# A change to a kernel

A Trainium2 kernel in raw Bass for eight cores. Each change is traced through the code before it is run; then its result is given, and at the end why.

## The inputs

From the reference program:

~~~python
kernel_name = 'mk_seq_postln_d2_jaxref_r8_5c4605'
~~~

The reference program's inputs, by name, type and shape, before any split over the cores:

~~~text
L0_attn_x: float32 [4, 1024, 128]
L0_attn_in_proj_w: float32 [4, 384, 128]
L0_attn_in_proj_b: float32 [4, 384]
L0_attn_out_proj_w: float32 [4, 128, 128]
L0_attn_out_proj_b: float32 [4, 128]
L0_attn_ffn1_w: float32 [4, 512, 128]
L0_attn_ffn1_b: float32 [4, 512]
L0_attn_ffn2_w: float32 [4, 128, 512]
L0_attn_ffn2_b: float32 [4, 128]
L0_attn_ln1_w: float32 [4, 128]
L0_attn_ln1_b: float32 [4, 128]
L0_attn_ln2_w: float32 [4, 128]
L0_attn_ln2_b: float32 [4, 128]
L0_attn_final_w: float32 [128]
L0_attn_final_b: float32 [128]
L0_ffn_w1_w: float32 [512, 128]
L0_ffn_w1_s: float32 [512]
L0_ffn_w2_w: float32 [512, 128]
L0_ffn_w2_s: float32 [512]
L0_ffn_h1_w: float32 [512, 512]
L0_ffn_h1_s: float32 [512]
L0_ffn_h2_w: float32 [512, 512]
L0_ffn_h2_s: float32 [512]
L0_ffn_w3_w: float32 [128, 512]
L0_ffn_w3_s: float32 [128]
L1_attn_Wq: float32 [128, 128]
L1_attn_bq: float32 [128]
L1_attn_Wk: float32 [128, 128]
L1_attn_bk: float32 [128]
L1_attn_Wv: float32 [128, 128]
L1_attn_bv: float32 [128]
L1_attn_Wp: float32 [128, 128]
L1_attn_bp: float32 [128]
L1_attn_lambda_q1: float32 [8, 1, 8]
L1_attn_lambda_k1: float32 [8, 1, 8]
L1_attn_lambda_q2: float32 [8, 1, 8]
L1_attn_lambda_k2: float32 [8, 1, 8]
L1_ffn_switch_w: float32 [128, 8]
L1_ffn_switch_b: float32 [8]
L1_ffn_w1: float32 [8, 128, 512]
L1_ffn_b1: float32 [8, 512]
L1_ffn_w2: float32 [8, 512, 128]
L1_ffn_b2: float32 [8, 128]
~~~

## The kernel

This version passes the check below. Parts that the changes do not touch are left out, as marked.

~~~python
import concourse.bass as bass
from concourse import mybir
from contextlib import ExitStack
import numpy as np
F32 = mybir.dt.float32
BF16 = mybir.dt.bfloat16
ALU = mybir.AluOpType
ACT = mybir.ActivationFunctionType
AX = mybir.AxisListType
CORES = 8
P = 128
B, T, D = 4, 1024, 128
LAYERS = 4
HEADS, HD = 16, 8
PAIRS = HEADS // 2
TEAM = 4
TEAMS = HEADS // TEAM
FF = 512
FT = FF // P
EXPERTS = 8
QT = T // P
HALF = T // 2
HT = HALF // P
# ... lines 24 to 26 left out
BLOCK_TILES = ((0, 4), (4, 2), (6, 2))
NBLK = len(BLOCK_TILES)
HROWS = 64
# ... lines 30 to 39 stand in the diff
N_COLS = B1 + FT
BV, BO, B2 = 0, 1, 2
# ... lines 42 to 44 left out
CAUSAL, DIFFERENTIAL = 0, 1
# ... lines 46 to 49 left out
CHAIN_TILES = ((0, 4), (4, 2))
# ... lines 51 to 56 left out
def act_cost(cols):
    return 0.11 + cols * 0.00083
def dve_cost(cols):
    return 0.09 + cols / 960
def pool_cost(cols):
    return 0.12 + cols * 0.0022
# ... lines 63 to 72 left out
        self.index, self.kind, self.layer, self.blk, self.team = index, kind, layer, blk, team
        self.causal = kind == CAUSAL
        self.tile0, self.nt, self.W = tile0, nt, nt * P
        self.keys = tile0 + nt if self.causal else QT
        self.first_diag = tile0 if self.causal else QT
        self.st0, self.pv0 = st0, pv0
# ... lines 79 to 90 left out
        self.at = {(h, j): (i, col) for i, b in enumerate(self.st) for col, h, j, _, _ in b}
        self.banks = []
        by_half = []
        for half in range(2):
# ... lines 95 to 129 left out
        (_, (r, h, kb, m, ends)), (_, other) = b
        return other == (r, h + 2, kb, m, ends)
def make_units():
    blocks = [(CAUSAL, l, i, t0, nt) for l in range(LAYERS) for i, (t0, nt) in enumerate(BLOCK_TILES)]
    blocks += [(DIFFERENTIAL, 1, b, b * HT // 2, HT // 2) for b in range(2)]
    units, st0, pv0 = [], 0, 0
    for kind, layer, blk, tile0, nt in blocks:
        for team in range(TEAMS):
# ... lines 138 to 143 left out
        self.index, self.blk, (self.tile0, self.nt) = index, blk, BLOCK_TILES[blk]
        self.W = self.nt * P
        self.ffn, self.project, self.final = ffn, project, final
        self.chain = CHAIN_OF[blk]
        self.base = CHAIN_TILES[self.chain][0]
        self.own = slice(self.base, self.base + self.nt)
        self.tiles = slice(self.tile0, self.tile0 + self.nt)
        self.cols = slice(self.tile0 * P, (self.tile0 + self.nt) * P)
        mine = [a for a in earlier if a.chain == self.chain]
        self.prev = mine[-1] if mine else None
        self.projected = sum(a.project is not None for a in mine)
        self.norms = (["first"] if ffn is not None else []) + ["second"] + (["third"] if final else [])
def make_sides():
    sides = []
    for blk in range(NBLK):
        sides.append(Side(len(sides), blk, None, 0, False, sides))
    for l in range(LAYERS):
        for blk in range(NBLK):
            sides.append(Side(len(sides), blk, l, l + 1 if l + 1 < LAYERS else None, l + 1 == LAYERS, sides))
    return sides
class Plan:
    ENGINES = ("PE", "ACT", "DVE", "POOL", "SP")
    def __init__(self):
        self.tasks, self.followers, self.order, self.bank, self.lodger = {}, {}, {}, {}, {}
        self.totals, self.totals_at, self.start = {}, {}, {}
        self.sequence = {"score": [], "turned": []}
    def add(self, engine, task, cost, after=(), rank=5, signals=(), takes=False, frees=None, half=None, at=0.0,
            lands=0.0, table=None, mode="full"):
        assert task not in self.tasks, task
        self.tasks[task] = dict(engine=engine, cost=cost, missing=len(set(after)), rank=(rank, len(self.tasks)),
                                signals=(signals,) if isinstance(signals, str) else signals, takes=takes, frees=frees,
                                half=half, ready=at, lands=lands, table=table, mode=mode)
        if half is not None:
            self.sequence[task[0]].append(len(self.tasks) - 1)
        self.followers.setdefault(task, [])
        for other in set(after):
            self.followers.setdefault(other, []).append(task)
# ... lines 181 to 185 left out
        self.order = {e: [] for e in self.ENGINES}
# ... lines 187 to 290 left out
    def next_fill(self, can, free):
# ... lines 292 to 302 left out
        def half(t):
# ... lines 304 to 306 left out
        fewest = sorted(may, key=lambda w: self.open[w])
        for what in fewest:
# ... lines 309 to 314 stand in the diff
    of_block = {}
    for u in units:
        of_block.setdefault((u.kind, u.layer, u.blk), []).append(u)
    into = {(a.project, a.blk): a for a in sides if a.project is not None}
# ... lines 319 to 321 left out
    def norm(who, which, nt, after, rank=1, spread=True):
# ... lines 323 to 332 left out
    def item(task, cost, after, freed_by, rank=0):
        add("PE", task, cost, after, rank, signals=("full",), takes=True)
        plan.empties[freed_by] = task
    plan.empties = {}
    for a in sides:
        k, c, nt, W = a.index, a.chain, a.nt, a.W
# ... lines 339 to 345 stand in the diff
            add("ACT", ("copy", k, "turn"), act_cost(W), [("turn", k)], 0, signals=("emptied",), frees=("turn", k))
            was = []
            if a.prev and a.prev.ffn is not None:
                was = [("scale2", a.prev.index)] if a.prev.final else [("add", a.prev.index, "ffn2")]
# ... lines 350 to 360 left out
            for t in range(nt):
                add("PE", ("ffn2", k, t), 1.08, [("gelu", k)] + ([("ffn2", k, t - 1)] if t else []), 0,
                    signals=("full",) if t == nt - 1 else (), takes=t == 0)
# ... lines 364 to 372 stand in the diff
            l = a.project
# ... lines 374 to 413 stand in the diff
            price = dve_cost(cols) + (0.1 * (len(b) - 1) if not u.uniform(i) else 0)
            add("DVE", ("maxima", n, i), price, [("score", n, i)], 5, signals=("ring_free",), frees=("score", n, i))
# ... lines 416 to 418 left out
            signals=("max_step", "max_ready"))
# ... lines 420 to 426 stand in the diff
            add("PE", ("turned", n, i), 0.012 + u.seen(i) / 2400 + 0.08 * masked, [("max_rows", n)], 9, signals=("st_full",),
# ... lines 428 to 432 left out
        for i, (js, after) in enumerate(u.groups):
            needs = [("exp", n, after - 1)]
# ... lines 435 to 456 left out
    end = [("exp", last_causal, len(units[last_causal].st) - 1)]
    for h in range(2):
        finals = [a.index for a in sides if a.final and (a.blk == 0) == (h == 0)]
        normed = [("norm", k, "third", t) for k in finals for t in range(sides[k].nt)]
# ... lines 461 to 468 stand in the diff
            pv = [("values", last_causal, len(units[last_causal].groups) - 1)]
# ... lines 470 to 483 left out
        for t in range(HT):
            add("DVE", ("t_norm", h, t), 0.34, [("t_root", h)], 1, signals=("t_xhat",))
# ... lines 486 to 503 stand in the diff
    add("ACT", ("pq1",), act_cost(HALF) + 0.04, [("pq_out", 1)], 0, signals=("pq1",))
# ... lines 505 to 531 stand in the diff
          diff_w, diff_wp, lambdas, switch_w, switch_b, moe_w1, moe_b1, moe_w2, moe_b2,
          ident_in, identb_in, eye_in, later_in, q_extra, k_extra, out):
    ctx = ExitStack()
    with ctx:
        def sb(name, shape, dt=F32):
            return ctx.enter_context(nc.sbuf_tensor(name, shape, dt))
        ident = sb("ident", [P, P])
        identb = sb("identb", [P, P], BF16)
        eye = sb("eye", [P, HROWS], BF16)
        later = sb("later", [P, 2, 2, P], BF16)
        zeros = sb("zeros", [P, P])
# ... lines 543 to 545 left out
        own = sb("own", [P, 2])
# ... lines 547 to 561 left out
        lam = sb("lam", [P, 4, HEADS // 2, HD])
# ... lines 563 to 581 left out
        q32s, k32s = ([sb(f"{x}32_{c}", [P, n * P]) for c, (_, n) in enumerate(CHAIN_TILES)] for x in "qk")
        q_parts, k_parts = ([sb(f"{x}_part{c}", [P, 3, n * P], BF16) for c, (_, n) in enumerate(CHAIN_TILES)] for x in "qk")
        q32, k32, q_part, k_part = q32s[0], k32s[0], q_parts[0], k_parts[0]
        k_buf = sb("k_buf", [P, 2, PAIRS, T], BF16)
        hidden = k_buf[:].rearrange("p l a t -> p (l a t)").bitcast(F32)
        hidA = hidden[:, 0:FT * T].rearrange("p (f t) -> p f t", f=FT)
        q_bufs = [sb(f"q_buf{i}", [P, PAIRS, nt * P], BF16) for i, (_, nt) in enumerate(BLOCK_TILES)]
        diff_bufs = [q_bufs[0][:].rearrange("p a t -> p (a t)")[:, b * PAIRS * HALF // 2:(b + 1) * PAIRS * HALF // 2]
                     .rearrange("p (a t) -> p a t", a=PAIRS) for b in range(2)]
# ... lines 591 to 599 left out
        maxT = sb("maxT", [8 * TEAM, 2, P], BF16)
# ... lines 601 to 607 left out
        gate = sb("gate", [P, HT, EXPERTS])
# ... lines 609 to 616 stand in the diff
            a.wait_ge(turned, 4 * (h + 1))
            nc.scalar.activation(dst[:, h * HALF:(h + 1) * HALF], bank(b0 + h), ACT.Identity).then_inc(signal, 1)
# ... lines 619 to 629 left out
        def lambda_mean(v):
# ... lines 631 to 635 left out
                                    ALU.subtract).then_inc(S0["lambda_step"], 1)
# ... lines 637 to 653 stand in the diff
                     + "".join(f" loaded{e}" for e in range(EXPERTS)))
        units, sides = make_units(), make_sides()
# ... lines 656 to 659 left out
        into = {(a.project, a.blk): a for a in sides if a.project is not None}
        causal_units = [u for u in units if u.causal]
        last = causal_units[-1]
        last_of = {(u.kind, u.layer, u.blk): u for u in units}
        ALL_EXPS = last.st0 + len(last.st)
        ALL_VALUES = last.pv0 + len(last.groups)
        def norm_begin(v, s, src, tiles, norms=0, at=0):
# ... lines 667 to 674 left out
        def norm_end(v, s, src, dst, tiles, norms=0, at=0):
# ... lines 676 to 685 left out
                .then_inc(s["rstd"], 1)
# ... lines 687 to 709 stand in the diff
                   for l in range(LAYERS)]
        LATE = [(tw1[:], tern_w1), (tw2[:], tern_w2), (th1[:], tern_h1), (th2[:], tern_h2), (tw3[:], tern_w3),
# ... lines 712 to 730 stand in the diff
            for v_aug in v_augs:
                nc.gpsimd.memset(v_aug[:, :, :, HD:HD + 1], 1.0).then_inc(S0["memset"], 1)
# ... lines 733 to 738 left out
        def emptied(item):
# ... lines 740 to 742 left out
        def queries_of(u):
            return q_bufs[u.blk] if u.causal else diff_bufs[u.blk]
# ... lines 745 to 748 left out
        def tern_cols(h):
            return slice(h * HALF, (h + 1) * HALF)
        def tern_tiles(h):
            return slice(h * HT, (h + 1) * HT)
        def weights_landed(e, l):
            e.wait_ge(S0[f"weights{l}"], 16 * len(WEIGHTS[l]))
            if l == 0:
                e.wait_ge(S0["qkv0"], 16 * len(QKV0))
        with nc.Block() as block:
            @block.sync
            def _(sp):
                def x0(k):
# ... lines 761 to 821 stand in the diff
                    else:
                        done = [(("h1", "h2")[(e - LAYERS) // 2], 1, FT - 1)]
                    sp.wait_ge(C["full"], max(value("full", task) for task in done))
                    for dst, src in ((ew1[e], moe_w1[e]), (ew2[e], moe_w2[e])):
# ... lines 826 to 839 stand in the diff
                    u = units[n]
# ... lines 841 to 899 left out
                    nc.gpsimd.tensor_tensor(full[:, 0:a.W], full[:, 0:a.W], part[:, 0, 0:a.W], ALU.subtract).then_inc(C["rest0"], 1)
# ... lines 901 to 904 left out
                    nc.gpsimd.tensor_tensor(part[:, 2, 0:a.W], full[:, 0:a.W], part[:, 1, 0:a.W], ALU.subtract).then_inc(C["part30"], 1)
# ... lines 906 to 909 left out
                does = {"split": split, "normalise": normalise, "bias": bias, "bias2": bias2, "sum": sum_, "root": root, "rest": rest,
# ... lines 911 to 918 left out
            def _(pe):
                def into_bank(item):
                    if plan.lodger[item]:
                        pe.wait_ge(*emptied(plan.lodger[item]))
# ... lines 923 to 941 stand in the diff
                        col, (r, head, kb, m, _) = u.banks[i][step]
# ... lines 943 to 950 left out
                def turned_scores(u, i, step, begins, ends):
                    b, places = bank_of(("turned", u.index, i)), u.diagonals("turned", i)
# ... lines 953 to 1043 left out
                def ffn2(k, t):
                    a = sides[k]
                    dst = bank_of(("ffn2", k, 0)) if t else into_bank(("ffn2", k, 0))
                    pe.wait_ge(C["gelu"], value("gelu", ("gelu", k)))
# ... lines 1048 to 1051 left out
                        mm.then_inc(C["full"], 1)
                def turn2(k):
# ... lines 1054 to 1060 stand in the diff
                    def run(k):
                        a = sides[k]
                        dst = into_bank(("qk"[o], k))
                        if a.project == 0:
                            pe.wait_ge(S0["qkv0"], 16 * len(QKV0))
                        else:
                            weights_landed(pe, a.project)
                        pe.wait_ge(C["emptied"], value("emptied", ("copy", k, "turn2")))
# ... lines 1069 to 1143 left out
            def _(e):
                def copy(k, name):
# ... lines 1146 to 1160 left out
                    nc.scalar.activation(dst, src, ACT.Identity, bias=bias_, scale=scale_).then_inc(C["emptied"], 1)
                def gelu(k):
                    a = sides[k]
                    e.wait_ge(C["emptied"], max(value("emptied", ("copy", k, f)) for f in range(FT)))
                    hid = hids[a.chain][:, :, 0:a.W]
                    nc.scalar.activation(hid, hid, ACT.Gelu).then_inc(C["gelu"], 1)
                def k_out(k):
                    a = sides[k]
# ... lines 1169 to 1183 stand in the diff
                        e.wait_ge(C["emptied"], value("emptied", ("k_out", k)))
                    nc.scalar.activation(part[:, 0, 0:a.W], full[:, 0:a.W], ACT.Identity).then_inc(C["part1"], 1)
                def part2(k, x_):
# ... lines 1187 to 1191 left out
                def exp(n, i):
# ... lines 1193 to 1211 left out
                def silu(h, f):
                    e.wait_ge(C["full"], value("full", ("gate", h, f)))
                    nc.scalar.activation(hidA[:, f, tern_cols(h)], bank_of(("gate", h, f)), ACT.Silu,
                                         scale=tcols[:, S_W1 + f:S_W1 + f + 1]).then_inc(N["silu"], 1)
                def tern_gelu(what, dst, col, signal):
                    def run(h, f):
                        e.wait_ge(C["full"], value("full", (what, h, f)))
                        nc.scalar.activation(dst[:, f, tern_cols(h)], bank_of((what, h, f)), ACT.Gelu,
                                             scale=tcols[:, col + f:col + f + 1]).then_inc(signal, 1)
                    return run
# ... lines 1222 to 1230 stand in the diff
                def pk2(h):
                    e.wait_ge(R["pk_rest"], value("pk_rest", ("pk_rest", h)))
                    nc.scalar.activation(k_part[:, 1, :], k32[:, :], ACT.Identity).then_inc(R["pk2"], 1)
                def pq1():
                    e.wait_ge(R["q_step"], 1)
                    nc.scalar.activation(q_part[:, 0, :], q32[:, :], ACT.Identity).then_inc(R["pq1"], 1)
                def pq2():
# ... lines 1238 to 1252 left out
            def _(v):
# ... lines 1254 to 1276 left out
                        .then_inc(A["max_found"], 1)
                def max_out(n):
# ... lines 1279 to 1285 stand in the diff
                    u = units[n]
                    v.wait_ge(A["ring_full"], value("ring_full", ("turn_out", n)))
                    if n >= 2:
                        v.wait_ge(A["normed"], value("normed", ("normalise", n - 2)))
                    src = bank_of(("turn_out", n))[:, 0:u.W].rearrange("p (t h c) -> p t h c", t=u.nt, h=TEAM)
                    nc.vector.tensor_copy(o_sum[:, n % 2, 0:u.nt], src[:, :, :, 0:HD + 1]).then_inc(A["ring_free"], 1)
# ... lines 1292 to 1295 left out
                def add(k, name):
                    a = sides[k]
                    item = ("proj", k) if name == "proj" else ("ffn2", k, 0)
                    ready = "bias" if name == "proj" else "bias2"
                    v.wait_ge(C[ready], value(ready, (ready, k)))
                    v.wait_ge(C["full"], value("full", item if name == "proj" else ("ffn2", k, a.nt - 1)))
                    nc.vector.tensor_tensor(x[:, a.tiles, :], xb[:, a.own, :], tokens(bank_of(item)[:, 0:a.W]), ALU.add)\
                        .then_inc(C["added"], 1)
# ... lines 1304 to 1371 left out
                    nc.vector.tensor_tensor(full[:, :], full[:, :], part[:, 0, :], ALU.subtract).then_inc(C["rest1"], 1)
# ... lines 1373 to 1375 left out
                    nc.vector.tensor_tensor(part[:, 2, :], full[:, :], part[:, 1, :], ALU.subtract).then_inc(C["part31"], 1)
# ... lines 1377 to 1411 left out
                    nc.vector.scalar_tensor_tensor(out=k32[:, :], in0=bank_of(("pk", h)), scalar=tcols[:, T_BK:T_BK + 1],
                                                   in1=k_part[:, 0, :], op0=ALU.add, op1=ALU.subtract).then_inc(R["pk_rest"], 1)
                def pk3(h):
                    v.wait_ge(R["pk2"], value("pk2", ("pk2", h)))
                    nc.vector.tensor_tensor(k_part[:, 2, :], k32[:, :], k_part[:, 1, :], ALU.subtract).then_inc(R["pk3"], 1)
# ... lines 1417 to 1429 left out
                    nc.vector.tensor_tensor(q32[:, :], q32[:, :], q_part[:, 0, :], ALU.subtract).then_inc(R["pq_rest"], 1)
                def pq3():
                    v.wait_ge(R["pq2"], 1)
                    nc.vector.tensor_tensor(q_part[:, 2, :], q32[:, :], q_part[:, 1, :], ALU.subtract).then_inc(R["pq3"], 1)
# ... lines 1434 to 1442 left out
                    nc.vector.tensor_scalar(x_own[:, :, :], x[:, 0:HT, :], own[:, 0:1], None, ALU.mult).then_inc(R["own_step"], 1)
# ... lines 1444 to 1579 left out
def kernel(**inputs):
# ... lines 1581 to 1589 left out
    def spread(v):
# ... lines 1591 to 1597 stand in the diff
        columns(a("ln1_w")[i]), columns(a("ln1_b")[i]), columns(a("ln2_w")[i]), columns(a("ln2_b")[i]),
# ... lines 1599 to 1606 left out
    pos = np.arange(T)
    ident = np.eye(P, dtype=np.float32)
    at = np.arange(P)
    eye = np.eye(HROWS, dtype=np.float32)[at % HROWS].astype(bf16)
    masked = np.where(at[:, None] > at[None, :], MASKED, 0.0)
# ... lines 1612 to 1629 stand in the diff
        "x": x_tiles[0], "own": spread(halves[0]),
# ... lines 1631 to 1662 left out
~~~

## The check

Each version is built for the chip and then run in the instruction-level simulator with its race detector on. The run must end, and the outputs must be finite and agree with the reference within bounds. A version can fail by a data race, a semaphore race, a deadlock, NaN or inf, wrong values, a read of memory that it has not written, or a refusal by the build. The simulator fills memory that was never written with NaN and refuses most reads of bytes that still belong to an earlier tile.

## Change 1, to the kernel above

~~~diff
--- before.py
+++ after.py
@@ -30,10 +30,10 @@
 Q_PARTS = (0, 0, 0, 1, 2, 1)
 K_PARTS = (1, 2, 0, 0, 0, 1)
 PART_BLOCKS = len(Q_PARTS)
-PART_ROWS = PART_BLOCKS * HD
-MAX_ROW = PART_ROWS + 6
-EXTRA_ROWS = HROWS - PART_ROWS
+PARTS = 3
 ROW_BLOCKS = HROWS // HD
+EXTRA_BLOCKS = ROW_BLOCKS - PART_BLOCKS
+MAX_ROW, MAX_STEP = PART_BLOCKS, HROWS // 2
 MASKED = -1e30
 LOWEST = -3e38
 LN1_W, LN1_B, LN2_W, LN2_B, BQ, BK, B1 = 0, 1, 2, 3, 4, 5, 6
@@ -309,6 +309,9 @@
             if free >= 2 and len(may[what]) > 1 and half(may[what][0]) != half(may[what][1]):
                 return may[what][:2]
         return may[fewest[0]][:1]
+LATE_COUNTS = {"weights0": 3, "k_extra1": 2, "weights1": 6, "lambdas": 1, "later": 12, "weights2": 6, "weights3": 6}
+def late(name):
+    return [("late", name, i) for i in range(LATE_COUNTS[name])]
 def make_plan(units, sides):
     plan = Plan()
     add = plan.add
@@ -339,7 +342,7 @@
         behind = [("v", a.prev.index)] if a.prev and a.prev.project is not None else []
         if a.ffn is not None:
             l, team = a.ffn, of_block[CAUSAL, a.ffn, a.blk]
-            weights = [("late", f"weights{l}")]
+            weights = late(f"weights{l}")
             before = into[l, a.blk].index if l == 0 else out_of[l - 1, a.blk].index
             x_ready = [("stats", before, "second", t) for t in range(nt)] if l == 0 else [("add", before, "ffn2")]
             item(("turn", k), 0.22 * nt, [("normalise", u.index) for u in team] + behind, ("copy", k, "turn"))
@@ -364,9 +367,9 @@
             add("DVE", ("add", k, "ffn2"), dve_cost(W) + 0.03, [("ffn2", k, nt - 1), ("bias2", k)], 1, signals=("added",),
                 frees=("ffn2", k, 0))
         if a.final:
-            add("SP", ("x0", k), 0.1, [("copy", k, "turn")], 3, lands=2.5)
+            add("SP", ("x0", k), 0.47, [("copy", k, "turn")], 3, lands=2.5)
             add("DVE", ("scale", k), dve_cost(W), norm(k, "second", nt, [("add", k, "ffn2")]), 1, signals=("scaled",))
-            add("POOL", ("sum", k), pool_cost(W), [("x0", k), ("add", k, "ffn2"), ("late", "later")], 3, signals=("sum",))
+            add("POOL", ("sum", k), pool_cost(W), [("x0", k), ("add", k, "ffn2")] + late("later"), 3, signals=("sum",))
             add("DVE", ("scale2", k), dve_cost(W), [("scale", k), ("sum", k)], 1, signals=("scaled",))
             norm(k, "third", nt, [("scale2", k)])
         if a.project is not None:
@@ -374,40 +377,41 @@
             here = [("add", k, "ffn2")] if a.ffn is not None else []
             at = 0.0
             if l == 0:
-                at = (4.0, 7.0, 7.0)[a.blk]
+                at = (3.7, 6.8, 6.8)[a.blk]
                 add("SP", ("landed", k), 0.0, (), 0, at=at)
                 here = [("landed", k)] + ([("turn2", a.prev.index)] if a.prev else [])
-            weights = [("late", f"weights{l}")] if l else [("landed", 0)]
+            weights = late(f"weights{l}") if l else [("landed", 0)]
             item(("turn2", k), 0.22 * nt, norm(k, "second", nt, here) + weights + (behind if a.ffn is None else []), ("copy", k, "turn2"))
             add("ACT", ("copy", k, "turn2"), act_cost(W) + 0.17, [("turn2", k)], 0, signals=("emptied",), frees=("turn2", k))
             item(("q", k), f32_cost(W), [("copy", k, "turn2")], ("q_out", k))
             item(("k", k), f32_cost(W), [("copy", k, "turn2")], ("k_out", k))
             item(("v", k), 0.27 * nt, [("copy", k, "turn2")], ("v_out", k))
-            done = [("write", a.prev.index, 2), ("part3", a.prev.index, "q"), ("part3", a.prev.index, "k")] \
-                if a.prev and a.prev.project is not None else []
+            behind2 = a.prev is not None and a.prev.project is not None
+            done = [("part3", a.prev.index, "q"), ("part3", a.prev.index, "k")] if behind2 else []
+            moved = [("load", a.prev.index, part) for part in range(3)] if behind2 else []
             add("DVE", ("q_out", k), dve_cost(W) + 0.1, [("q", k)] + done, 1, signals=("added",), frees=("q", k))
             add("ACT", ("k_out", k), act_cost(W) + 0.09, [("k", k)] + done, 0, signals=("emptied",), frees=("k", k))
             old = [("values", u.index, len(u.groups) - 1) for u in of_block[CAUSAL, l - 2, NBLK - 1][-1:]] if l > 1 else []
             add("DVE", ("v_out", k), dve_cost(W) + 0.03, [("v", k)] + old, 2, signals=("added",), frees=("v", k))
             splits = "DVE" if k == 0 else "POOL"
             for x in "qk":
-                add("ACT", ("part1", k, x), act_cost(W) + 0.04, [(x + "_out", k)] + done, 0, signals=("part1",))
+                add("ACT", ("part1", k, x), act_cost(W) + 0.04, [(x + "_out", k)] + moved, 0, signals=("part1",))
                 add(splits, ("rest", k, x), pool_cost(W) if k else dve_cost(W), [("part1", k, x)], 1, signals=(f"rest{int(k == 0)}",))
                 add("ACT", ("part2", k, x), act_cost(W) + 0.04, [("rest", k, x)], 0, signals=("part2",))
                 add(splits, ("part3", k, x), pool_cost(W) if k else dve_cost(W), [("part2", k, x)], 1, signals=(f"part3{int(k == 0)}",))
+            exps = [("exp", u.index, len(u.st) - 1) for u in of_block[CAUSAL, l - 1, a.blk][-1:]] if l else []
             for part in range(3):
-                add("SP", ("write", k, part), 0.15, [(f"part{part + 1}", k, x) for x in "qk"], 1, lands=3.2)
-            exps = [("exp", u.index, len(u.st) - 1) for u in of_block[CAUSAL, l - 1, a.blk][-1:]] if l else []
-            add("SP", ("load", k), 0.5, [("write", k, part) for part in range(3)] + exps, 0, lands=3.5)
+                add("SP", ("load", k, part), 0.55 * 2 * (3 - part), [(f"part{part + 1}", k, x) for x in "qk"] + exps, 1, lands=3.0)
     def attend(u, rank):
         n = u.index
         for i, b in enumerate(u.banks):
             masked = bool(u.diagonals("score", i))
             needs = []
             if u.causal:
-                needs = [("load", into[u.layer, blk].index) for blk in range(u.blk + 1)]
+                needs = [("load", into[u.layer, blk].index, part) for blk in range(u.blk + 1) for part in range(3)]
             else:
-                needs = [("keys", kb, u.team // 2) for kb in sorted({s[1][2] for s in b})] + [("queries", u.blk, u.team // 2)]
+                needs = [("keys", kb, part) for kb in sorted({s[1][2] for s in b}) for part in range(3)]
+                needs += [("queries", u.blk, part) for part in range(4)]
             cols = sum(s[1][3] for s in b)
             add("PE", ("score", n, i), 0.012 + cols / 2400 + 0.08 * masked, needs, 9, signals=("ring_full",), takes=True,
                 half=u.half("score", i))
@@ -420,7 +424,7 @@
         add("PE", ("turn_max", n), 0.06, [("split", n)], 1, signals=("ring_full",), takes=True)
         add("DVE", ("max_out", n), 0.2, [("turn_max", n)] + ([("max_rows", n - 2)] if n >= 2 else []), 0, signals=("ring_free",),
             frees=("turn_max", n))
-        add("SP", ("max_rows", n), 0.12, [("max_out", n)], 0, lands=2.6)
+        add("SP", ("max_rows", n), 0.6, [("max_out", n)], 0, lands=2.1)
         for i, b in enumerate(u.st):
             at = u.st0 + i
             masked = bool(u.diagonals("turned", i))
@@ -461,8 +465,8 @@
         item(("t_turn", h), 1.25, normed, ("t_copy", h, "in"), 3)
         add("ACT", ("t_copy", h, "in"), act_cost(HALF), [("t_turn", h)], 0, signals=("emptied",), frees=("t_turn", h))
         for f in range(FT):
-            late = [("late", "later")] + ([("silu", h, f - 2)] if f >= 2 else end)
-            item(("gate", h, f), 0.87, [("t_copy", h, "in")] + late, ("silu", h, f), 3)
+            tables = late("later") + ([("silu", h, f - 2)] if f >= 2 else end)
+            item(("gate", h, f), 0.87, [("t_copy", h, "in")] + tables, ("silu", h, f), 3)
             item(("up", h, f), 0.87, [("t_copy", h, "in"), ("gate", h, f)], ("mul", h, f), 3)
             add("ACT", ("silu", h, f), act_cost(HALF) + 0.1, [("gate", h, f)] + end, 2, signals=("silu",), frees=("gate", h, f),
                 table="gelu")
@@ -486,18 +490,17 @@
         item(("p_turn", h), 1.25, [("t_norm", h, t) for t in range(HT)], ("t_copy", h, "out"), 1)
         add("ACT", ("t_copy", h, "out"), act_cost(HALF), [("p_turn", h), ("up", h, FT - 1)], 0, signals=("emptied",),
             frees=("p_turn", h))
-        was = [("pk3", 0), ("k_written", 0, 2)] if h else []
+        was = [("pk3", 0)] if h else []
+        moved = [("keys", 0, part) for part in range(3)] if h else []
         item(("pk", h), 0.87, [("t_copy", h, "out")], ("pk_rest", h), 1)
         item(("pq", h), 0.87, [("t_copy", h, "out")], ("pq_out", h), 1)
         item(("pv", h), 1.2, [("t_copy", h, "out")], ("pv_out", h), 1)
-        add("ACT", ("pk1", h), act_cost(HALF) + 0.09, [("pk", h)] + was, 0, signals=("pk1",))
+        add("ACT", ("pk1", h), act_cost(HALF) + 0.09, [("pk", h)] + was + moved, 0, signals=("pk1",))
         add("DVE", ("pk_rest", h), dve_cost(HALF), [("pk1", h)] + was, 1, signals=("pk_rest",), frees=("pk", h))
         add("ACT", ("pk2", h), act_cost(HALF) + 0.04, [("pk_rest", h)], 0, signals=("pk2",))
         add("DVE", ("pk3", h), dve_cost(HALF), [("pk2", h)], 1, signals=("pk3",))
         for part, after in enumerate(("pk1", "pk2", "pk3")):
-            add("SP", ("k_written", h, part), 0.1, [(after, h)], 1, lands=3.2)
-        for half in range(2):
-            add("SP", ("keys", h, half), 0.2, [("k_written", h, part) for part in range(3)] + end, 1 + half, lands=3.0)
+            add("SP", ("keys", h, part), 0.55 * (3 - part), [(after, h)] + end, 1, lands=3.0)
         add("DVE", ("pq_out", h), dve_cost(HALF) * (2 if h else 1) + 0.1, [("pq", h)] + ([("pq_out", 0)] if h else []), 1,
             signals=("q_half",), frees=("pq", h))
         add("DVE", ("pv_out", h), dve_cost(HALF), [("pv", h)] + pv, 2, signals=("pv_out",), frees=("pv", h))
@@ -505,27 +508,25 @@
     add("DVE", ("pq_rest",), dve_cost(HALF), [("pq1",)], 1, signals=("pq_rest",))
     add("ACT", ("pq2",), act_cost(HALF) + 0.04, [("pq_rest",)], 0, signals=("pq2",))
     add("DVE", ("pq3",), dve_cost(HALF), [("pq2",)], 1, signals=("pq3",))
-    for part, after in enumerate(("pq1", "pq2", "pq3")):
-        add("SP", ("q_written", part), 0.1, [(after,)], 0, lands=3.2)
+    wide = of_block[CAUSAL, LAYERS - 1, 0][-1]
     for b in range(2):
-        for half in range(2):
-            add("SP", ("queries", b, half), 0.15, [("q_written", part) for part in range(3)] + end, 1 + 2 * b + half, lands=3.0)
+        for part, after in enumerate(("pq1", "pq2", "pq3")):
+            add("SP", ("queries", b, part), 0.55 * (3 - part), [(after,)], b, lands=3.0)
+        add("SP", ("queries", b, 3), 1.0, [("exp", wide.index, len(wide.st) - 1)], 6, lands=3.0)
     add("DVE", ("own",), 1.4, [("t_norm", h, t) for h in range(2) for t in range(HT)], 6, signals=("own_step",) * 2)
-    add("DVE", ("lambda_sums",), 1.0, [("late", "lambdas")], 8, signals=("lambda_step",) * 4)
+    add("DVE", ("lambda_sums",), 1.0, late("lambdas"), 8, signals=("lambda_step",) * 4)
     add("ACT", ("lambda_exp",), 0.3, [("lambda_sums",)], 7, signals=("lambda_exp",), table="exp")
     add("DVE", ("lambda_mean",), 0.5, [("lambda_exp",)], 8, signals=("lambda_step",) * 3)
-    add("SP", ("bias",), 0.1, end, 8)
+    add("SP", ("bias",), 0.47, end, 8)
     for e in range(EXPERTS):
         done = [("ffn2", a.index, a.nt // 2 - 1) for a in sides if a.ffn == e] if e < LAYERS else \
             [(("h1", "h2")[(e - LAYERS) // 2], 1, FT - 1)]
-        add("SP", ("expert", e), 0.2, done + end, 8, lands=4.0)
-    at = 20.0
-    for l in range(LAYERS):
-        add("SP", ("late", f"weights{l}"), 0.5, (), 6, at=at, lands=4.0)
-        at += 8
-    for name in ("lambdas", "q_extra1", "later"):
-        add("SP", ("late", name), 0.2 + (1.0 if name == "later" else 0), (), 6, at=at, lands=5.0)
-        at += 4
+        add("SP", ("expert", e), 0.95, done + end, 8, lands=4.0)
+    at = 30.0
+    for name, n in LATE_COUNTS.items():
+        for i in range(n):
+            add("SP", ("late", name, i), 0.47, (), 7, at=at, lands=4.5)
+            at += 1.0
     return plan
 def build(nc, x_in, own_in, layer_wi, layer_wo, layer_f1, layer_f2, layer_cols, layer_rows,
           tern_w1, tern_w2, tern_h1, tern_h2, tern_w3, tail_cols, tail_rows,
@@ -609,8 +610,6 @@
         psum = ctx.enter_context(nc.psum_tensor("psum", [P, 8 * 512], F32))
         def bank(i):
             return psum[:, i * 512:(i + 1) * 512]
-        q_rows = nc.dram_tensor("q_rows", (2, ROW_BLOCKS, HD, PAIRS, 2, T), BF16, kind="Internal").ap()
-        k_rows = nc.dram_tensor("k_rows", (2, PART_BLOCKS, HD, PAIRS, 2, T), BF16, kind="Internal").ap()
         def signals(stage, names):
             return {n: ctx.enter_context(nc.semaphore(f"{stage}_{n}")) for n in names.split()}
         def turned_half(a, turned, signal, dst, b0, h):
@@ -637,17 +636,17 @@
             v.wait_ge(S0["lambda_step"], 6)
             nc.vector.tensor_scalar(lam_mean[:, 3:4], lam_mean[:, 2:3], 2.0 / HEADS, -LAMBDA_INIT,
                                     ALU.mult, ALU.add).then_inc(S0["lambda_step"], 1)
-        S0 = signals("setup", "x0 x1 qkv0 k_extra q_extra0 q_extra1 weights0 weights1 weights2 weights3 lambdas constants later memset low"
+        S0 = signals("setup", "x0 x1 qkv0 ident k_extra0 k_extra1 weights0 weights1 weights2 weights3 lambdas constants later memset low"
                      " lambda_step lambda_exp")
-        LOADED = "".join(f" q_loaded{b}{half} k_loaded{b}{half}" for b in range(NBLK) for half in range(2))
+        LOADED = "".join(f" q_loaded{b} k_loaded{b}" for b in range(NBLK))
+        MOVED, EXTRA = 16 * PART_BLOCKS, 16 * EXTRA_BLOCKS
         A = signals("attention", "ring_full ring_free st_full exp_done pv_done o_evac o_step o_recip normed max_ready max_step max_found"
                     " max_rows0 max_rows1" + LOADED)
-        C = signals("chain", "full emptied added bias bias2 gelu part1 part2 rest0 rest1 part30 part31 written0 written1 loaded"
+        C = signals("chain", "full emptied added bias bias2 gelu part1 part2 rest0 rest1 part30 part31"
                     " x0_0 x0_1 x0_2 scaled sum"
                     + "".join(f" {n}{c}" for n in ("stats", "moments", "var", "rstd", "xhat") for c in range(2)))
         N = signals("tern", "silu mul g1 g2 t_scaled t_sum t_stats t_moments t_var t_rstd t_xhat")
-        R = signals("project", "pk1 pk_rest pk2 pk3 pq1 pq_rest pq2 pq3 q_half q_step pv_out own_step k_written0 k_written1 q_written"
-                    + "".join(f" keys{h}{half} queries{h}{half}" for h in range(2) for half in range(2)))
+        R = signals("project", "pk1 pk_rest pk2 pk3 pq1 pq_rest pq2 pq3 q_half q_step pv_out own_step keys0 keys1 queries0 queries1")
         LN = " stats moments var rstd xhat"
         SF = signals("mix", "mixed attn_turned attnT bias proj resid" + LN)
         SM = signals("moe", "turned xnT bias_loaded logits step gate hidden gelu y tmp acc stored lexp" + LN
@@ -687,23 +686,18 @@
         def turn_tensor(pe, signal, src, tiles, b0):
             for t in range(tiles):
                 nc.tensor.transpose(bank(b0 + t // 4)[:, token_cols(t)], src[:, t, :], ident[:, :]).then_inc(signal, 1)
-        def write_part(e, kind, part, src, cols, dst, order, signal):
-            n = cols.stop - cols.start
-            blocks = [i for i in range(len(order)) if order[i] == part]
-            step = blocks[1] - blocks[0] if len(blocks) > 1 else 1
-            e.dma_start(dst[kind, blocks[0]:blocks[-1] + 1:step, :, :, :, cols].rearrange("b d a h t -> (d a h) b t"),
-                        src[:, part, 0:n].unsqueeze(1).broadcast_to([P, len(blocks), n])).then_inc(signal, 16)
-        def load_queries(e, kind, buf, cols, half, signal):
-            pairs = slice(half * PAIRS // 2, (half + 1) * PAIRS // 2)
-            for h in range(2):
-                e.dma_start(buf[HROWS * h:HROWS * (h + 1), pairs, :],
-                            q_rows[kind, :, :, pairs, h, cols].rearrange("b d a t -> (b d) a t")).then_inc(signal, 16)
-        def load_keys(e, kind, par, cols, half, signal):
-            pairs = slice(half * PAIRS // 2, (half + 1) * PAIRS // 2)
-            for h in range(2):
-                e.dma_start(k_buf[HROWS * h:HROWS * h + PART_ROWS, par, pairs, cols],
-                            k_rows[kind, :, :, pairs, h, cols].rearrange("b d a t -> (b d) a t")).then_inc(signal, 16)
-        CONSTANTS = [(ident, ident_in), (identb, identb_in), (eye, eye_in), (later, later_in), (own, own_in)]
+        def move_part(e, part, src, buf, order, signal):
+            for block in range(PART_BLOCKS):
+                if order[block] == part:
+                    e.dma_start(buf[block::ROW_BLOCKS], src).then_inc(signal, 16)
+        def load_extra(e, buf, src, signal):
+            for i in range(EXTRA_BLOCKS):
+                e.dma_start(buf[PART_BLOCKS + i::ROW_BLOCKS], src[i]).then_inc(signal, 16)
+        def load_q_extra(e, kind, buf, cols, signal):
+            load_extra(e, buf, q_extra[kind, :, :, :, cols], signal)
+        def load_k_extra(e, par, signal):
+            load_extra(e, k_buf[:, par], k_extra.unsqueeze(2).broadcast_to([EXTRA_BLOCKS, 2 * HD, PAIRS, T]), signal)
+        CONSTANTS = [(identb, identb_in), (eye, eye_in), (later, later_in), (own, own_in)]
         QKV0 = [(wi[:, 0], layer_wi[0]), (lcols[:, 0], layer_cols[0]), (lrows[:, 0], layer_rows[0])]
         WEIGHTS = [[(wo[:, l], layer_wo[l]), (f1[:, l], layer_f1[l]), (f2[:, l], layer_f2[l])]
                    + ([(wi[:, l], layer_wi[l]), (lcols[:, l], layer_cols[l]), (lrows[:, l], layer_rows[l])] if l else [])
@@ -712,19 +706,19 @@
                 (tcols[:], tail_cols), (sw[:], switch_w), (eb1[:], moe_b1), (dwi[:], diff_w), (dwo[:], diff_wp),
                 (trows[:], tail_rows), (swb[:], switch_b)]
         LATE_LOADS = {f"weights{l}": WEIGHTS[l] for l in range(LAYERS)}
-        LATE_LOADS |= {"lambdas": [(lam[:], lambdas)], "q_extra1": [(q_rows[1, PART_BLOCKS:], q_extra[1])], "later": LATE}
+        LATE_LOADS |= {"lambdas": [(lam[:], lambdas)], "later": LATE}
         def set_up_loads(sp):
             sp.dma_start(x[:, 0:4], x_in[:, 0:4]).then_inc(S0["x0"], 16)
             for dst, src in QKV0:
                 sp.dma_start(dst, src).then_inc(S0["qkv0"], 16)
+            sp.dma_start(ident[:], ident_in).then_inc(S0["ident"], 16)
+            sp.dma_start(x[:, 4:8], x_in[:, 4:8]).then_inc(S0["x1"], 16)
+            load_q_extra(sp, 0, q_bufs[0], sides[0].cols, A["q_loaded0"])
+            load_k_extra(sp, 0, S0["k_extra0"])
             for dst, src in CONSTANTS:
                 sp.dma_start(dst[:], src).then_inc(S0["constants"], 16)
-            sp.dma_start(x[:, 4:8], x_in[:, 4:8]).then_inc(S0["x1"], 16)
-            sp.dma_start(q_rows[0, PART_BLOCKS:], q_extra[0]).then_inc(S0["q_extra0"], 16)
-            for par in range(2):
-                for h in range(2):
-                    sp.dma_start(k_buf[HROWS * h + PART_ROWS:HROWS * (h + 1), par, :, :],
-                                 k_extra.unsqueeze(1).broadcast_to([EXTRA_ROWS, PAIRS, T])).then_inc(S0["k_extra"], 16)
+            for blk in range(1, NBLK):
+                load_q_extra(sp, 0, q_bufs[blk], sides[blk].cols, A[f"q_loaded{blk}"])
         def set_up_pool(g):
             nc.gpsimd.memset(zeros[:], 0.0).then_inc(S0["memset"], 1)
             nc.gpsimd.memset(minus_one[:], -1.0).then_inc(S0["memset"], 1)
@@ -761,61 +755,48 @@
                     a = sides[k]
                     sp.wait_ge(C["emptied"], value("emptied", ("copy", k, "turn")))
                     sp.dma_start(attn[:, a.tiles, :], x_in[:, a.tiles, :]).then_inc(C[f"x0_{a.blk}"], 16)
-                def write(k, part):
+                def load(k, part):
                     a = sides[k]
                     l, thirds = a.project, f"part3{int(k == 0)}"
-                    if l > 0 and part == 0:
-                        for half in range(2):
-                            sp.wait_ge(A[f"q_loaded{a.blk}{half}"], 32 * l)
-                            sp.wait_ge(A[f"k_loaded{a.blk}{half}"], 32 * l)
+                    if part == 0 and l > 0:
+                        u = last_of[CAUSAL, l - 1, a.blk]
+                        sp.wait_ge(A["exp_done"], u.st0 + len(u.st))
                     if part < 2:
                         name = ("part1", "part2")[part]
                         sp.wait_ge(C[name], max(value(name, (name, k, x)) for x in "qk"))
                     else:
                         sp.wait_ge(C[thirds], max(value(thirds, ("part3", k, x)) for x in "qk"))
-                    written = C[f"written{a.chain}"]
-                    write_part(sp, 0, part, q_parts[a.chain], a.cols, q_rows, Q_PARTS, written)
-                    write_part(sp, 0, part, k_parts[a.chain], a.cols, k_rows, K_PARTS, written)
-                def load(k):
-                    a = sides[k]
-                    l = a.project
-                    sp.wait_ge(C[f"written{a.chain}"], 16 * 6 * (a.projected + 1))
-                    if l == 0:
-                        sp.wait_ge(S0["q_extra0"], 16)
-                        sp.wait_ge(S0["k_extra"], 64)
-                    else:
-                        u = last_of[CAUSAL, l - 1, a.blk]
-                        sp.wait_ge(A["exp_done"], u.st0 + len(u.st))
-                    for half in range(2):
-                        load_queries(sp, 0, q_bufs[a.blk], a.cols, half, A[f"q_loaded{a.blk}{half}"])
-                        load_keys(sp, 0, l % 2, a.cols, half, A[f"k_loaded{a.blk}{half}"])
+                    move_part(sp, part, q_parts[a.chain][:, part, 0:a.W], q_bufs[a.blk], Q_PARTS, A[f"q_loaded{a.blk}"])
+                    move_part(sp, part, k_parts[a.chain][:, part, 0:a.W], k_buf[:, l % 2, :, a.cols], K_PARTS,
+                              A[f"k_loaded{a.blk}"])
                 def max_rows(n):
                     u = units[n]
                     sp.wait_ge(A["ring_free"], value("ring_free", ("max_out", n)))
-                    for h in range(2):
-                        r = HROWS * h + MAX_ROW
-                        sp.dma_start(queries_of(u)[r:r + 2, 2 * u.team:2 * u.team + 2, :],
-                                     maxT[4 * u.nt * h:4 * u.nt * (h + 1), n % 2, :]).then_inc(A[f"max_rows{n % 2}"], 16)
-                def late(name):
-                    for dst, src in LATE_LOADS[name]:
+                    sp.dma_start(queries_of(u)[MAX_ROW::MAX_STEP, 2 * u.team:2 * u.team + 2, :],
+                                 maxT[0:8 * u.nt, n % 2, :]).then_inc(A[f"max_rows{n % 2}"], 16)
+                def late(name, i):
+                    if name == "k_extra1":
+                        e = PART_BLOCKS + i
+                        sp.dma_start(k_buf[e::ROW_BLOCKS, 1], k_extra[i].unsqueeze(1).broadcast_to([2 * HD, PAIRS, T]))\
+                            .then_inc(S0["k_extra1"], 16)
+                    else:
+                        dst, src = LATE_LOADS[name][i]
                         sp.dma_start(dst, src).then_inc(S0[name], 16)
-                def k_written(h, part):
+                def keys(h, part):
                     name = ("pk1", "pk2", "pk3")[part]
                     sp.wait_ge(R[name], value(name, (name, h)))
-                    write_part(sp, 1, part, k_part, tern_cols(h), k_rows, K_PARTS, R[f"k_written{h}"])
-                def keys(h, half):
-                    sp.wait_ge(R[f"k_written{h}"], 16 * 3)
                     sp.wait_ge(A["exp_done"], ALL_EXPS)
-                    load_keys(sp, 1, 1, tern_cols(h), half, R[f"keys{h}{half}"])
-                def q_written(part):
-                    name = ("pq1", "pq2", "pq3")[part]
-                    sp.wait_ge(R[name], 1)
-                    write_part(sp, 1, part, q_part, slice(0, HALF), q_rows, Q_PARTS, R["q_written"])
-                def queries(b, half):
-                    sp.wait_ge(R["q_written"], 16 * 3)
-                    sp.wait_ge(S0["q_extra1"], 16)
-                    sp.wait_ge(A["exp_done"], ALL_EXPS)
-                    load_queries(sp, 1, diff_bufs[b], slice(b * HALF // 2, (b + 1) * HALF // 2), half, R[f"queries{b}{half}"])
+                    move_part(sp, part, k_part[:, part, :], k_buf[:, 1, :, tern_cols(h)], K_PARTS, R[f"keys{h}"])
+                def queries(b, part):
+                    u = last_of[CAUSAL, LAYERS - 1, 0]
+                    sp.wait_ge(A["exp_done"], u.st0 + len(u.st))
+                    cols = slice(b * HALF // 2, (b + 1) * HALF // 2)
+                    if part == PARTS:
+                        load_q_extra(sp, 1, diff_bufs[b], cols, R[f"queries{b}"])
+                    else:
+                        name = ("pq1", "pq2", "pq3")[part]
+                        sp.wait_ge(R[name], 1)
+                        move_part(sp, part, q_part[:, part, cols], diff_bufs[b], Q_PARTS, R[f"queries{b}"])
                 def expert(e):
                     if e < LAYERS:
                         done = [("ffn2", a.index, a.nt - 1) for a in sides if a.ffn == e]
@@ -826,14 +807,14 @@
                         sp.dma_start(dst, src).then_inc(SM[f"loaded{e}"], 16)
                 def bias():
                     sp.dma_start(eb2[:], moe_b2).then_inc(SM["bias_loaded"], 16)
-                does = {"x0": x0, "write": write, "load": load, "max_rows": max_rows, "late": late, "k_written": k_written,
-                        "keys": keys, "q_written": q_written, "queries": queries, "expert": expert, "bias": bias}
+                does = {"x0": x0, "load": load, "max_rows": max_rows, "late": late, "keys": keys, "queries": queries,
+                        "expert": expert, "bias": bias}
                 set_up_loads(sp)
                 for what, *at in plan.order["SP"]:
                     if what != "landed":
                         does[what](*at)
                 for par in range(2):
-                    sp.wait_ge(A[f"max_rows{par}"], 32 * (len(units) // 2))
+                    sp.wait_ge(A[f"max_rows{par}"], 16 * (len(units) // 2))
             @block.gpsimd
             def _(g):
                 def split(n):
@@ -923,19 +904,21 @@
                     return bank_of(item)
                 def open_scores(u, i):
                     into_bank(("score", u.index, i))
-                    half = u.team // (TEAMS // 2)
+                    if u.index == 0:
+                        pe.wait_ge(S0["constants"], 16 * len(CONSTANTS))
                     if u.causal:
-                        pe.wait_ge(A[f"q_loaded{u.blk}{half}"], 32 * (u.layer + 1))
+                        pe.wait_ge(S0[f"k_extra{u.layer % 2}"], EXTRA)
+                        pe.wait_ge(A[f"q_loaded{u.blk}"], EXTRA + MOVED * (u.layer + 1))
                         for b in range(u.blk + 1):
-                            pe.wait_ge(A[f"k_loaded{b}{half}"], 32 * (u.layer + 1))
+                            pe.wait_ge(A[f"k_loaded{b}"], MOVED * (u.layer + 1))
                     else:
-                        pe.wait_ge(R[f"queries{u.blk}{half}"], 32)
+                        pe.wait_ge(R[f"queries{u.blk}"], EXTRA + MOVED)
                         for kb in sorted({s[1][2] for s in u.banks[i]}):
-                            pe.wait_ge(R[f"keys{kb}{half}"], 32)
+                            pe.wait_ge(R[f"keys{kb}"], MOVED)
                 def open_turned(u, i):
                     into_bank(("turned", u.index, i))
                     if i == 0:
-                        pe.wait_ge(A[f"max_rows{u.index % 2}"], 32 * (u.index // 2 + 1))
+                        pe.wait_ge(A[f"max_rows{u.index % 2}"], 16 * (u.index // 2 + 1))
                 def score(u, i, step, begins, ends):
                     b, places = bank_of(("score", u.index, i)), u.diagonals("score", i)
                     if step >= 0:
@@ -1054,7 +1037,7 @@
                     a = sides[k]
                     dst = into_bank(("turn2", k))
                     if a.project == 0:
-                        pe.wait_ge(S0["constants"], 16 * len(CONSTANTS))
+                        pe.wait_ge(S0["ident"], 16)
                     pe.wait_ge(C[f"xhat{a.chain}"], value(f"xhat{a.chain}", ("norm", k, "second", a.nt - 1)))
                     turn_tiles(dst, xhat[:, a.own, :])
                 def project(o):
@@ -1169,15 +1152,17 @@
                     if a.projected:
                         name = f"part3{int(a.prev.index == 0)}"
                         e.wait_ge(C[name], value(name, ("part3", a.prev.index, "k")))
-                        e.wait_ge(C[f"written{a.chain}"], 16 * 6 * a.projected)
                     e.wait_ge(C["full"], value("full", ("k", k)))
                     nc.scalar.activation(k32s[a.chain][:, 0:a.W], bank_of(("k", k))[:, 0:a.W], ACT.Identity,
                                          bias=lcols[:, a.project, BK:BK + 1]).then_inc(C["emptied"], 1)
+                def moved(a):
+                    e.wait_ge(A[f"q_loaded{a.blk}"], EXTRA + MOVED * (a.project + 1))
+                    e.wait_ge(A[f"k_loaded{a.blk}"], MOVED * (a.project + 1))
                 def part1(k, x_):
                     a = sides[k]
                     full, part = (q32s, k32s)["qk".index(x_)][a.chain], (q_parts, k_parts)["qk".index(x_)][a.chain]
                     if a.projected:
-                        e.wait_ge(C[f"written{a.chain}"], 16 * 6 * a.projected)
+                        moved(a.prev)
                     if x_ == "q":
                         e.wait_ge(C["added"], value("added", ("q_out", k)))
                     else:
@@ -1222,9 +1207,9 @@
                 def pk1(h):
                     if h:
                         e.wait_ge(R["pk3"], value("pk3", ("pk3", 0)))
-                        e.wait_ge(R["k_written0"], 16 * 3)
+                        e.wait_ge(R["keys0"], MOVED)
                     else:
-                        e.wait_ge(C["written0"], 16 * 6 * LAYERS)
+                        moved(into[LAYERS - 1, 0])
                     e.wait_ge(C["full"], value("full", ("pk", h)))
                     nc.scalar.activation(k_part[:, 0, :], bank_of(("pk", h)), ACT.Identity, bias=tcols[:, T_BK:T_BK + 1])\
                         .then_inc(R["pk1"], 1)
@@ -1279,7 +1264,7 @@
                     u = units[n]
                     v.wait_ge(A["ring_full"], value("ring_full", ("turn_max", n)))
                     if n >= 2:
-                        v.wait_ge(A[f"max_rows{n % 2}"], 32 * (n // 2))
+                        v.wait_ge(A[f"max_rows{n % 2}"], 16 * (n // 2))
                     nc.vector.tensor_copy(maxT[0:8 * u.nt, n % 2, :], bank_of(("turn_max", n))[0:8 * u.nt, 0:P // 2].bitcast(BF16))\
                         .then_inc(A["ring_free"], 1)
                 def copy_out(n):
@@ -1591,7 +1576,7 @@
         return np.broadcast_to(v[None], (P,) + v.shape)
     def tiles(w):
         return w.reshape(-1, P, w.shape[-1]).transpose(1, 0, 2)
-    order = np.arange(D).reshape(PAIRS, 2, HD).transpose(2, 0, 1).reshape(D)
+    order = np.arange(D).reshape(PAIRS, 2, HD).transpose(1, 2, 0).reshape(D)
     def qkv(w_t):
         return np.concatenate([w_t[:, order], w_t[:, D + order], w_t[:, 2 * D:]], 1)
     layer_cols = np.stack([np.concatenate([
@@ -1612,18 +1597,19 @@
     later = np.stack([masked.reshape(2, HROWS, P), masked.T.reshape(2, HROWS, P)])
     later = np.concatenate([later.transpose(2, 0, 1, 3)] * 2).astype(bf16)
     slopes = ((2.0 ** -(2.0 ** -(np.log2(HEADS) - 3))) ** np.arange(1, HEADS + 1)).astype(np.float32)
-    q_heads = np.zeros((2, HEADS, EXTRA_ROWS, T), bf16)
+    half, places = HD // 2, [(1, i) for i in range(6)]
+    q_heads = np.zeros((2, HEADS, EXTRA_BLOCKS, HD, T), bf16)
+    k_rows = np.zeros((EXTRA_BLOCKS, HD, T), bf16)
+    k_rows[0, 0] = k_rows[0, half] = 1.0
     rest = slopes.copy()
     for i in range(3):
         part = rest.astype(bf16)
-        q_heads[0, :, 2 * i:2 * i + 2, :] = part[:, None, None]
+        for at_row, values in zip(places[2 * i:2 * i + 2], (pos // 256 * 256, pos % 256)):
+            q_heads[0, :, at_row[0], at_row[1]] = part[:, None]
+            k_rows[at_row] = values.astype(bf16)
         rest = rest - part.astype(np.float32)
-    q_extra = q_heads.reshape(2, PAIRS, 2, EXTRA_ROWS // HD, HD, T).transpose(0, 3, 4, 1, 2, 5)
-    k_extra = np.zeros((EXTRA_ROWS, T), bf16)
-    for i in range(3):
-        k_extra[2 * i] = (pos // 256 * 256).astype(bf16)
-        k_extra[2 * i + 1] = (pos % 256).astype(bf16)
-    k_extra[6:8] = 1.0
+    q_extra = q_heads.reshape(2, PAIRS, 2, EXTRA_BLOCKS, HD, T).transpose(0, 3, 2, 4, 1, 5).reshape(2, EXTRA_BLOCKS, 2 * HD, PAIRS, T)
+    k_extra = np.concatenate([k_rows, k_rows], 1)
     x_tiles = g["L0_attn_x"].reshape(B, QT, P, D).transpose(0, 2, 1, 3)
     halves = np.eye(2, dtype=np.float32)
     arrays = {
~~~

### Trace

1. Hunks in order.
 - Constants: PART_ROWS and EXTRA_ROWS go. PARTS=3, EXTRA_BLOCKS=2, MAX_ROW=6, MAX_STEP=32 arrive.
 - Plan: `late` tasks are counted. Writes and loads merge into `load` with a part; keys and queries likewise.
 - Buffers and semaphores: q_rows and k_rows in DRAM go. The written* semaphores go, and q_loaded/k_loaded become one per block.
 - SP helpers: `move_part`, `load_extra`, new setup order, `ident` on its own semaphore.
 - SP bodies: load, max_rows, late, keys, queries. PE waits, ACT waits (`moved`), DVE `max_out` threshold.
 - Host: `order`, q_extra and k_extra layouts.

2. Does the SBUF-to-SBUF move put elements in the right rows? `transpose(1, 2, 0)` makes a projected partition 64h + 8d + a. `buf[block::ROW_BLOCKS]` names partitions block + 8j, j = 0..15, shape [16, 8, W]. The source is [128, W]. Flat order on the source is (h,d),a,t and on the destination j=(8h+d),a,t. Block 0 takes rows 0, 8, ..., 120; block 5 takes 5, ..., 125. The partition step sits in dim 0, which is what the Trainium skill's DMA page asks for. Head h keeps to partitions 64h..64h+63. Q and K use the same scheme, so the contraction pairs equal (block, d). Differing shapes of equal size also occur in the printed old `max_rows` ([2,2,nt*P] from [4nt,P]), which built. Placement holds.

3. Extra rows: q_heads becomes (kind, E, h, d, a, T), reshaped to [2,2,16,8,T]; `load_extra` writes rows 6+8j and 7+8j. Block 7, d = 0..5 hold the slope parts and the position pieces, pairwise aligned. Block 6, d = 0 and 4 have ones in k. `MAX_ROW::MAX_STEP` names 6, 38, 70, 102, that is (h,d) = (0,0),(0,4),(1,0),(1,4), matching those ones. maxT[0:8nt] in order (h, part, pair, tile) is what the two old DMAs took, concatenated. Aligned.

4. Counts. Q_PARTS has 6 entries, so one layer's moves give 6 × 16 = 96 = MOVED on each of q_loaded and k_loaded. EXTRA = 32. Layer 0 waits 128, layer 1 224, layer 3 416; k waits 96, 192, 384. Differential: queries 96 + 32 = 128, keys 96. k_extra0 and k_extra1 each get 2 × 16 = 32. LATE has 5 + 7 = 12 entries, weights0 3, the others 6. max_rows is 16 per unit per parity, used in `open_turned`, `max_out` and the final wait. All agree.

5. Can a next-layer increment fill an earlier wait? `load(k, 0)` for l > 0 waits exp_done of the last unit of layer l-1 of that block, which needed the q_loaded total of layer l-1. Parts 1 and 2 have no such wait but follow part 0 on SP: same rank, later insertion and later readiness. The scheduler body is left out; the dependency chain part1, rest, part2 makes part 0 ready first. No overlap of counts appears.

6. Source reuse: `part1` waits `moved(a.prev)`, covering every part's transfer of the previous block in the chain, and rest, part2 and part3 follow through part1. `pk1(0)` waits `moved(into[3, 0])`. `pk1(1)` waits keys0 at 96. k_out writes only k32, which no DMA reads. Closed.

7. Setup: ident has its own wait in turn2 for project 0. identb, eye and later are waited in `open_scores` at unit 0 by PE. k_buf parity 1 extras are waited by `S0[f"k_extra{u.layer % 2}"]`, and every differential unit comes after a layer 1 unit on PE. The waits ahead of DVE's reads of `own` are left out.

8. Who clears the max rows between layers? Before: `load_queries` copied all ROW_BLOCKS, including the zero rows from q_extra, into q_bufs each layer. Each `score` therefore met zeros in the two max rows, although k held ones there (`k_extra[6:8] = 1.0`). Then `max_rows(n)` put the values in for `turned`.
 After: `load_q_extra(sp, 0, q_bufs[0], ...)` runs once, in setup, and for blocks 1 and 2 likewise. `load(k, part)` calls only `move_part`, which touches blocks 0..5. Rows 6, 38, 70, 102 of each q_buf are written by no other printed line than `max_rows`.
 Trip layer 0, block 0, team 0: rows hold 0, scores are s0, rows become -m0 (so that `turned` gives s0 - m0). Trip layer 1, same team: blocks 0..5 are replaced, rows 6, 38, 70, 102 still hold -m0.

9. Could `score` leave those rows out? Its matmul lines are left out as unchanged. A slice by PART_ROWS would now be an undefined name, one by MAX_ROW would now be 6 rows, and one by HROWS takes all 64. No contiguous slice keeps block 7 of d = 0..5 while skipping rows 6 and 38, because they interleave. The operand takes partitions from dim 0 stepping one row, as the Trainium skill's SBUF page states. So the stale rows enter the layer 1 scores.

10. Does the shift cancel? A softmax is shift invariant, so size decides. Layer 1: scores are s1 - m0, the maximum is m1 - m0, and `max_rows` overwrites the rows with -(m1 - m0). `turned` then yields s1 - m1 + m0, whose largest value is m0, not 0. The slopes multiply the absolute key position (`pos // 256 * 256` plus `pos % 256`) with nothing subtracting the query position. The first slope is 2^-0.5 = 0.707, so m0 is near 0.707 × query: query 200 gives about 141, query 1023 about 723. fp32 exp overflows above about 88. exp gives inf there; the sum is inf, its reciprocal 0, and inf × 0 is NaN.

11. Is there another clearing? `queries(b, 3)` does reload kind 1 extras for the differential units, so those are clean. Causal layers 1 to 3 get none. The Pool `split` and `exp` bodies are left out, but neither is changed, and the version before needed the value relative to zero rows. The first unit of layer 1 already fails in its later queries.

12. Weighing: transfers, counts and layouts close, and no missing order appears in printed lines. The stale max rows are met on every schedule, at layer 1 block 0 in the low-index heads, where exp is expected to overflow. Wrong finite values rank second, should the left-out exp code limit its argument; a race rests only on the unseen SP order. The forecast is inf or NaN in the causal attention of layer 1.

Verdict before the run: it produces NaN or inf (chance of passing: 14 in 100).

### Result

The version produced NaN or inf.

~~~text
NonfiniteError: dt.float32@psum_set:[[4096, 128], [1, 512]]_acted has 741 nonfinite elements, 1.13067626953125%
~~~

## Trying a fix

Steps 8 to 10 found it. 741 of the 65536 elements of the printed 128 by 512 activation result are nonfinite, likely `exp` over stale max rows. `load` must reload zeros after `exp_done`, before `score`; the `q_loaded` thresholds must count them.

~~~diff
--- before.py
+++ after.py
@@ -762,4 +762,5 @@
                         u = last_of[CAUSAL, l - 1, a.blk]
                         sp.wait_ge(A["exp_done"], u.st0 + len(u.st))
+                        load_q_extra(sp, 0, q_bufs[a.blk], a.cols, A[f"q_loaded{a.blk}"])
                     if part < 2:
                         name = ("part1", "part2")[part]
@@ -909,5 +910,5 @@
                     if u.causal:
                         pe.wait_ge(S0[f"k_extra{u.layer % 2}"], EXTRA)
-                        pe.wait_ge(A[f"q_loaded{u.blk}"], EXTRA + MOVED * (u.layer + 1))
+                        pe.wait_ge(A[f"q_loaded{u.blk}"], (EXTRA + MOVED) * (u.layer + 1))
                         for b in range(u.blk + 1):
                             pe.wait_ge(A[f"k_loaded{b}"], MOVED * (u.layer + 1))
@@ -1157,5 +1158,5 @@
                                          bias=lcols[:, a.project, BK:BK + 1]).then_inc(C["emptied"], 1)
                 def moved(a):
-                    e.wait_ge(A[f"q_loaded{a.blk}"], EXTRA + MOVED * (a.project + 1))
+                    e.wait_ge(A[f"q_loaded{a.blk}"], (EXTRA + MOVED) * (a.project + 1))
                     e.wait_ge(A[f"k_loaded{a.blk}"], MOVED * (a.project + 1))
                 def part1(k, x_):
~~~

Each causal layer now starts with zero max rows in all three blocks, and the thresholds become 128, 256, 384 and 512. The `exp_done` wait orders the reload after the old `turned` reads and `max_rows` writes, and after the counted increments. The differential units already reload theirs. The remaining risk is a race or a wrong value in later stages that the first stop hid. Chance of passing: 84 in 100.

The patched version passed the check.

The run confirms that reloading zeros and raising both thresholds suffices in the simulator; the patched version was not run on a chip. It cures the fault. It gives up a little: `load_q_extra` also rewrites block 7, whose values do not change, and `moved` makes ACT wait for the reload, which reuse of the part buffers does not need. The plan's `0.55 * 2 * (3 - part)` still leaves out the two added DMAs. No run shows that `exp` was the reported instruction, which the try only called likely.

## Why change 1 failed

A row that a later step overwrites has to be reset before a reader that needs its old value. The old kernel re-zeroed its max rows (54, 55, 118 and 119) each causal layer, because `load_queries` copied all rows of `q_rows`, the zeros of `q_extra` included. A chip would compute the same stale sum. The rule comes from the code.

The trace in hindsight. The forecast reached the real cause. Step 8 decided it, by asking who clears the max rows between layers; steps 9 and 10 carried it to the overflow.

One statement is false. Step 8: "written by no other printed line than `max_rows`". The setup `load_q_extra` writes them in all three buffers, and `queries(b, 3)` writes them in `q_bufs[0]` through `diff_bufs`. Neither acts between causal layers, so the finding stands.

Recounted and right for the failing version: 128, 224, 416; 96, 192, 384; 12 `LATE` entries; 0.707, 141, 723.

Steps 9 and 10 rested on left-out `score`, `split` and `exp` bodies; the result agrees with them. Step 5's SP order rested on the left-out scheduler. The patched version changes none of those parts and passes, which supports the reading without proving it.

To carry over. When a whole-buffer reload becomes a partial update, list every row the old copy refreshed. For each row that another step overwrites in between, find the line that now resets it before the next layer reads it.
